# A change to a kernel

A Trainium2 kernel in raw Bass. Each change is traced through the code before it is run; then its result is given, and at the end why.

## The inputs

The reference program's inputs, by name, type and shape:

~~~text
x: float32 [16, 256, 512]
ctx_2048: float32 [16, 256, 512]
L0_attn_Wq: float32 [512, 1024]
L0_attn_Wk: float32 [512, 256]
L0_attn_Wv: float32 [512, 256]
L0_attn_Wo: float32 [1024, 512]
L0_attn_lambda_q1: float32 [32]
L0_attn_lambda_k1: float32 [32]
L0_attn_lambda_q2: float32 [32]
L0_attn_lambda_k2: float32 [32]
L0_attn_gn_w: float32 [1024]
L0_attn_gn_b: float32 [1024]
L0_xattn_QW: float32 [256, 256]
L0_xattn_Qb: float32 [256]
L0_xattn_KW: float32 [256, 256]
L0_xattn_Kb: float32 [256]
L0_xattn_VW: float32 [256, 256]
L0_xattn_Vb: float32 [256]
L0_ffn_router_w: float32 [64, 512]
L0_ffn_w1: float32 [64, 192, 512]
L0_ffn_v1: float32 [64, 192, 512]
L0_ffn_w2: float32 [64, 192, 512]
~~~

## The kernel

This version passes the check below. Parts that the changes do not touch are left out, as marked.

~~~python
import math
from contextlib import ExitStack
import numpy as np
import concourse.bass as bass
from concourse import mybir
FP32 = mybir.dt.float32
BF16 = mybir.dt.bfloat16
I32 = mybir.dt.int32
ALU = mybir.AluOpType
ACT = mybir.ActivationFunctionType
AX = mybir.AxisListType
P = 128
B, T, D = 16, 256, 512
H, KV, DH = 16, 4, 32
TT = T // P
KC = D // P
HD = 2 * DH
UNITS = H // 2
NQK = 2 * H * DH + 2 * KV * DH
NQKV = NQK + KV * HD
ROPE_PARTS = [(0, 512), (512, 512), (1024, 256)]
BANK = 512
EXPERTS, TOPK, FF, CAP = 64, 8, 192, 64
# ... lines 24 to 29 stand in the diff
MASKED = 1e30
STEPS = [0, 2, 10, 8, 9]
HALFWAY = [0, 2, 2, 4, 9]
SLOTS = 8
# ... lines 34 to 40 stand in the diff
             ("qT", [P, UNITS, T]), ("kT", [P, 2, T]), ("ex", [P, 2, 4, 3 * P]), ("diff", [P, 2, 2, 3 * P]),
             ("diffT", [P, 2, 2, 3 * P]), ("spare", [P, 2048]), ("v", [P, TT, KV * HD]), ("v_next", [P, TT, KV * HD]),
             ("pad", [P, 2048]),
             ("wo_sb", [P, UNITS, D]), ("oT", [P, UNITS, T]),
             ("wx_sb", [P, 3, TT, T]), ("ct", [P, TT, D]), ("xn2", [P, TT, D]), ("qx", [P, 2, D])]
AT, SLAB = {}, 0
for _name, _shape in SLAB_PLAN:
    AT[_name] = SLAB
# ... lines 49 to 52 left out
class Ring:
    def __init__(self, banks, names, before, lead, per, r):
        self.names, self.done, self.at = names, 0, {}
        before = dict(before)
        for n, name in enumerate(names):
# ... lines 58 to 64 left out
    def next(self, name):
        assert self.names[self.done] == name, (self.names[self.done], name)
        self.done += 1
        return self[name]
    def ended(self):
        assert self.done == len(self.names)
# ... lines 71 to 84 left out
class Round:
    BANKS = ([4, 5], [6, 7])
    def __init__(self, key, stages, used):
        self.key, self.stages, self.names = key, stages, turn_names(stages)
        self.before = [dict(u) for u in used[0]]
        self.lead = list(used[1])
        repeats = B - 3 if key == "loop" else 1
        for k, names in enumerate(self.names):
# ... lines 93 to 98 left out
    def at(self, r):
        r = r if self.key == "loop" else None
        return [Ring(self.BANKS[k], names, self.before[k], self.lead[k], len(names) // len(self.BANKS[k]), r)
                for k, names in enumerate(self.names)]
# ... lines 103 to 109 left out
class Place:
    def __init__(self, nc, slab, base):
        self.nc, self.slab, self.base = nc, slab, base
    def at(self, name, shape, offset):
        assert offset + 4 * math.prod(shape[1:]) <= self.slab, name
        return self.nc.alloc_sbuf_tensor_at(name, shape, FP32, offset=self.base + offset)
def build(nc, x, ctx, wqkv, wo, wx, wr, cols, tabs, wexp, out, table, toks):
    with ExitStack() as stack:
        psum = stack.enter_context(nc.psum_tensor("psum", [P, 8, BANK], FP32))
        base = (nc.sbuf_base + 31) // 32 * 32
        stack.enter_context(nc.sbuf_tensor("slab", [P, SLAB // 4], FP32))
        place = Place(nc, SLAB, base)
        w_slot = [place.at(f"w_slot{n}", [P, WPAIR], at) for n, at in enumerate(SLOT_AT)]
        w_in = [stack.enter_context(nc.semaphore(f"w_in{n}")) for n in range(SLOTS)]
        found = stack.enter_context(nc.sbuf_tensor("found", [EXPERTS, CAP], FP32))
        tab = stack.enter_context(nc.sbuf_tensor("tab", [P, TAB], FP32))
        with ExitStack() as st:
            attention(nc, st, psum, place, x, ctx, wqkv, wo, wx, wr, cols, tabs, wexp, out, table, found, tab, w_slot, w_in)
        with ExitStack() as st:
            experts(nc, st, psum, wexp, out, table, toks, found, tab, w_slot, w_in)
def alone(eng):
    eng.nop(nofuse=True)
def attention(nc, st, psum, place, x, ctx, wqkv, wo, wx, wr, cols, tabs, wexp, out, table, found, tab, w_slot, w_in):
    def sb(name, shape, dt=FP32):
        return st.enter_context(nc.sbuf_tensor(name, shape, dt))
    def sem(name):
        return st.enter_context(nc.semaphore(name))
    slab = {name: place.at(name, shape, AT[name]) for name, shape in SLAB_PLAN if name not in ("pad", "spare")}
    wqkv_sb, wo_sb, wx_sb = slab["wqkv_sb"], slab["wo_sb"], slab["wx_sb"]
    wr_sb = sb("wr_sb", [P, KC, EXPERTS])
    col = sb("col", [P, COLS])
    ident = tab[:, IDENT:IDENT + P]
# ... lines 142 to 147 left out
    keys = sb("keys", [EXPERTS, CAP + T])
# ... lines 149 to 152 left out
    x1 = sb("x1", [P, TT, D])
    kx, vx = sb("kx", [P, 2, D]), sb("vx", [P, 4, T])
    pr, prT = sb("pr", [P, 4, D]), sb("prT", [P, 4, D])
# ... lines 156 to 164 left out
    prob, rest, chosen, pexp, keyed = (sb(n, [P, TT, EXPERTS]) for n in ("prob", "rest", "chosen", "pexp", "keyed"))
    top = sb("top", [P, TT, TOPK])
    consts_in, later_in = sem("consts_in"), sem("later_in")
    wqkv_in = [sem(f"wqkv_in{n}") for n in range(3)]
    made = sem("made")
    zeroed, spare_done = sem("zeroed"), sem("spare_done")
    lam_exp = sem("lam_exp")
    x_in, ctx_in, x1_load = sem("x_in"), sem("ctx_in"), sem("x1_load")
    full = {n: sem(f"bank{n}_full") for n in range(4, 8)}
    free = {n: sem(f"bank{n}_free") for n in range(4, 8)}
    stats, ve_in, rooted, normed = ([sem(f"{n}_{m}") for m in ("first", "later")]
                                    for n in ("stats", "ve_in", "rooted", "normed"))
    k_roped, rope_sum = sem("k_roped"), sem("rope_sum")
    v_in = sem("v_in")
    head_full, head_low, head_done = ([sem(f"head{h}_{n}") for h in range(2)] for n in ("full", "low", "done"))
    share_in, shared, diff_in = sem("share_in"), sem("shared"), sem("diff_in")
    gstat, gdev_in, groot, gdone = sem("gstat"), sem("gdev_in"), sem("groot"), sem("gdone")
    xmax, xnorm = sem("xmax"), sem("xnorm")
    row_in, rmax_in = sem("row_in"), sem("rmax_in")
    sorted_in = sem("sorted_in")
    out_done, row_done = sem("out_done"), sem("row_done")
    step = [None] + [sem(f"step{n}") for n in range(1, 5)]
    def begin(eng, ring, name):
        bank, turn = ring.next(name)
        eng.wait_ge(free[bank], turn)
        return psum[:, bank, :], full[bank]
    def filled(eng, ring, name):
        bank, turn = ring[name]
        eng.wait_ge(full[bank], turn)
        return psum[:, bank, :], free[bank]
# ... lines 195 to 215 left out
    def _(sp):
        def rows_of(a, i):
            return a[bass.ds(i * T, T), :].rearrange("(t p) d -> p t d", p=P)
        sp.dma_start(tab[:, :], tabs).then_inc(consts_in, 16)
        sp.dma_start(xt[:, :, :], rows_of(x, 0)).then_inc(x_in, 16)
        sp.dma_start(col[:, :], cols).then_inc(consts_in, 16)
        for n in range(3):
            s = slice(n * BANK, (n + 1) * BANK)
            sp.dma_start(wqkv_sb[:, :, s], wqkv[:, :, s]).then_inc(wqkv_in[n], 16)
        for dst, src in ((wo_sb[:, :, :], wo), (wx_sb[:, :, :, :], wx), (wr_sb[:, :, :], wr)):
# ... lines 226 to 232 stand in the diff
            turns, sums = rd.at(r)
            if 3 in rd.stages:
                b = r - 1
                if not rd.first(3):
                    sp.wait_ge(out_done, 16 * b)
                    alone(sp)
                    sp.wait_ge(normed[1], 2 * TT * b)
                    alone(sp)
                sp.dma_start(x1[:, :, :], rows_of(x, b)).then_inc(x1_load, 16)
            if rd.key == B - 1:
                bank, turn = ROUNDS["loop"].at(B - 2)[0]["qT3"]
                sp.wait_ge(full[bank], turn)
                for n in range(3):
                    weights(n)
            if rd.key == B:
                bank, turn = ROUNDS[B - 1].at(B - 1)[1][f"pv{UNITS - 1}"]
                sp.wait_ge(full[bank], turn)
# ... lines 250 to 252 left out
                sp.wait_ge(full[bank], turn)
                weights(6)
                bank, turn = sums["vx1"]
                sp.wait_ge(full[bank], turn)
                weights(7)
            if 1 in rd.stages and more:
                sp.wait_ge(normed[0], TT * (r + 2))
                alone(sp)
                sp.dma_start(xt[:, :, :], rows_of(x, r + 2)).then_inc(x_in, 16)
            if 4 in rd.stages:
                sp.wait_ge(row_in, r - 1)
                alone(sp)
                sp.dma_start(rows_of(table, r - 2), row[:, :, :]).then_inc(row_done, 16)
            if 3 in rd.stages and 2 in rd.stages:
                bank, turn = sums["vx1"]
                sp.wait_ge(full[bank], turn)
                alone(sp)
                sp.dma_start(ct[:, :, :], rows_of(ctx, r)).then_inc(ctx_in, 16)
            if 3 in rd.stages:
                emptied(sp, sums, "h1")
                alone(sp)
                sp.dma_start(rows_of(out, r - 1), x1[:, :, :]).then_inc(out_done, 16)
# ... lines 275 to 277 left out
            body(r, ROUNDS["loop"])
        body(B - 2, ROUNDS["loop"], more=False)
        for r in range(B - 1, B + 2):
            body(r, ROUNDS[r])
        sp.wait_ge(out_done, 16 * B)
        sp.wait_ge(row_done, 16 * B)
    @block.gpsimd
# ... lines 285 to 291 stand in the diff
            turns, sums = rd.at(r)
            s1, s2, s3 = (n in rd.stages for n in (1, 2, 3))
            def root(later, b, n):
                k, per = 2 * later + n, (2 * TT if later else TT)
                pool.wait_ge(stats[later], b * per + (n + 1))
                alone(pool)
                nc.gpsimd.tensor_scalar(ve[:, k:k + 1], mv[:, k, 1:2], EPS, None, ALU.add).then_inc(ve_in[later], 1)
                pool.wait_ge(ve_in[later], b * per + (n + 1))
                nc.gpsimd.tensor_tensor(rstd[:, k:k + 1], ve[:, k:k + 1], half[:, 0:1], ALU.pow).then_inc(rooted[later], 1)
            def rope(k):
# ... lines 302 to 306 left out
                nc.gpsimd.tensor_tensor(qk[:, k // 3, lo:lo + n], rope1[:, k % 2, 0:n], rope2[:, k % 2, 0:n],
                                        ALU.add).then_inc(rope_sum, 1)
            def shares(j):
                pool.wait_ge(share_in, r * UNITS + (j + 1))
                alone(pool)
                for t in range(TT):
                    for h in range(2):
                        s, k = slice(t * P, P + 2 * t * P), 4 * t + 2 * h
                        ins = nc.gpsimd.tensor_scalar(ex[:, j % 2, 2 * h, s], ex[:, j % 2, 2 * h, s],
                                                      rden[:, j % 2, k:k + 1], None, ALU.mult)
                ins.then_inc(shared, 1)
# ... lines 318 to 350 left out
    def _(act):
        act.wait_ge(zeroed, 3)
        act.wait_ge(spare_done, 16)
        act.wait_ge(made, 3)
        nc.scalar.activation(lam[:, :], dots[:, :], ACT.Exp).then_inc(lam_exp, 1)
        def body(r, rd, part="ab"):
            turns, sums = rd.at(r)
            s1, s2, s3, s4 = (n in rd.stages for n in (1, 2, 3, 4))
            def exponentials(j, h):
                act.wait_ge(head_low[h], r * UNITS + (j + 1))
                for q in (2 * h, 2 * h + 1):
                    for t in range(TT):
                        s, k = slice(t * P, P + 2 * t * P), 4 * t + q
                        ins = nc.scalar.activation(ex[:, j % 2, q, s], psum[:, q, s], ACT.Exp,
                                                   bias=low[:, j % 2, k:k + 1], scale=-1.0,
                                                   accum_out=den[:, j % 2, k:k + 1])
                ins.then_inc(head_done[h], 1)
            def turned(j):
                for h in range(2):
                    ps, freed = filled(act, turns, f"dT{j}{h}")
                    nc.scalar.copy(diffT[:, j % 2, h, :], ps[:, 0:3 * P]).then_inc(freed, 1)
            def value(t):
                ps, freed = filled(act, sums, f"kv{t}")
                act.wait_ge(k_roped, (r + 1) * TT + (t + 1))
                nc.scalar.copy(v_next[:, t, :], ps[:, 256:512]).then_inc(freed, 1)
            def halves(ring, name, dst):
                ps, freed = filled(act, ring, name)
                nc.scalar.copy(dst, ps.rearrange("p (a b) -> p a b", a=dst.shape[1])).then_inc(freed, 1)
# ... lines 379 to 384 left out
            def context_weights(q):
                act.wait_ge(xmax, (r - 1) * 4 + (q + 1))
                bank, _ = sums[f"x{q}"]
                nc.scalar.activation(pr[:, q, :], psum[:, bank, :], ACT.Exp, bias=lowx[:, q:q + 1], scale=-1.0,
                                     accum_out=denx[:, q:q + 1]).then_inc(free[bank], 1)
            def route(t):
                act.wait_ge(rmax_in, (r - 2) * TT + (t + 1))
                bank, _ = sums[f"route{t}"]
                nc.scalar.activation(pexp[:, t, :], psum[:, bank, 0:EXPERTS], ACT.Exp, bias=rnm[:, t:t + 1],
# ... lines 394 to 406 left out
            def gap2():
                if s4:
                    act.wait_ge(sorted_in, (r - 2) * (2 * CAP // 8) + 1)
                    ps, freed = filled(act, turns, "keyT")
                    alone(act)
                    nc.scalar.copy(keys[:, CAP:CAP + T], ps[0:EXPERTS, 0:T]).then_inc(freed, 1)
# ... lines 413 to 470 left out
    def _(dve):
        vec = nc.vector
        dve.wait_ge(consts_in, 16 * 2)
        vec.tensor_tensor(prod[:, 0, :], col[:, LAM:LAM + DH], col[:, LAM + DH:LAM + 2 * DH], ALU.mult)
        vec.tensor_tensor(prod[:, 1, :], col[:, LAM + 2 * DH:LAM + 3 * DH], col[:, LAM + 3 * DH:LAM + 4 * DH],
                          ALU.mult).then_inc(made, 1)
        vec.tensor_scalar(gnw[:, :], col[:, GW:GW + UNITS], 1.0 - LAMBDA_INIT, None, ALU.mult)
        vec.tensor_scalar(gnb[:, :], col[:, GB:GB + UNITS], 1.0 - LAMBDA_INIT, None, ALU.mult)
        vec.tensor_copy(ident_b[:, :], ident)
        vec.tensor_scalar(neg_qb[:, :], col[:, QB:QB + 2], -1.0, None, ALU.mult)
        vec.tensor_copy(tri_b[:, :, :], tab[:, TRI:TRI + 2 * P].rearrange("p (a b) -> p a b", a=2)).then_inc(made, 1)
        dve.wait_ge(made, 2)
        vec.tensor_reduce(dots[:, :], prod[:, :, :], AX.X, ALU.add).then_inc(made, 1)
        vec.tensor_copy(keycol[:, :], tab[:, KEY0:KEY0 + TT]).then_inc(made, 1)
        dve.wait_ge(lam_exp, 1)
        vec.scalar_tensor_tensor(out=neglam[:, :], in0=lam[:, 1:2], scalar=LAMBDA_INIT, in1=lam[:, 0:1],
                                 op0=ALU.subtract, op1=ALU.subtract).then_inc(made, 1)
        dve.wait_ge(made, 5)
        dve.wait_ge(zeroed, 3)
        def body(r, rd, part="ab"):
# ... lines 491 to 494 left out
            def after(stage, ins):
                steps[stage] += 1
                ins.then_inc(step[stage], 1)
                dve.wait_ge(step[stage], batch[stage] * STEPS[stage] + steps[stage])
# ... lines 499 to 503 left out
            def normalise(later, n, src, dst):
                k, per = 2 * later + n, (2 * TT if later else TT)
                dve.wait_ge(rooted[later], batch[3 if later else 1] * per + (n + 1))
                vec.tensor_scalar(dst, src, mv[:, k, 0:1], rstd[:, k:k + 1], ALU.subtract, ALU.mult).then_inc(normed[later], 1)
            def halves(ring, name, dst):
                ps, freed = filled(dve, ring, name)
                vec.tensor_copy(dst, ps.rearrange("p (a b) -> p a b", a=dst.shape[1])).then_inc(freed, 1)
            def rope(k):
# ... lines 512 to 517 left out
                src = ps[:, 0:n].rearrange("p (g d) -> p g d", d=DH)
# ... lines 519 to 524 left out
                ins = vec.tensor_tensor(a, src, cos.unsqueeze(1).broadcast_to([P, g, DH]), ALU.mult)
                ins.then_inc(freed if part < 2 else k_roped, 1)
            def lowest(j, h):
                dve.wait_ge(head_full[h], (r * UNITS + (j + 1)) * 2)
                for t in range(TT):
                    at = 4 * t + 2 * h
                    ins = vec.tensor_reduce(low[:, j % 2, at:at + 2], psum[:, 2 * h:2 * h + 2, t * P:P + 2 * t * P],
                                            AX.X, ALU.min)
                ins.then_inc(head_low[h], 1)
            def reciprocals(j):
# ... lines 535 to 537 left out
                vec.tensor_scalar(cmul[:, j % 2, :], rd_[:, :, 1], neglam[:, 0:1], None, ALU.mult).then_inc(share_in, 1)
            def difference(j):
                dve.wait_ge(share_in, r * UNITS + (j + 1))
                dve.wait_ge(shared, r * UNITS + (j + 1))
                for t in range(TT):
                    for h in range(2):
                        s = slice(t * P, P + 2 * t * P)
                        ins = vec.scalar_tensor_tensor(out=diff[:, j % 2, h, s], in0=ex[:, j % 2, 2 * h + 1, s],
                                                       scalar=cmul[:, j % 2, 2 * t + h:2 * t + h + 1],
                                                       in1=ex[:, j % 2, 2 * h, s], op0=ALU.mult, op1=ALU.add)
                ins.then_inc(diff_in, 1)
# ... lines 549 to 563 left out
            def residual(t):
# ... lines 565 to 567 left out
                vec.tensor_tensor(x1[:, t, :], x1[:, t, :], ps, ALU.add).then_inc(freed, 1)
                emptied(dve, sums, f"wo{t}")
                measure(1, t, x1[:, t, :])
            def insert(n):
                b = (r - 2) * (2 * CAP // 8) + 1
                src, dst = keys[:, :], found[:, 8 * n:8 * n + 8]
# ... lines 574 to 578 left out
                vec.max(dst, src).then_inc(sorted_in, 1)
                dve.wait_ge(sorted_in, b + (2 * n + 1))
                alone(dve)
                if n < CAP // 8 - 1:
                    vec.match_replace(src, dst, src, 0.0).then_inc(sorted_in, 1)
                else:
                    vec.tensor_copy(keys[:, 0:CAP], found[:, :]).then_inc(sorted_in, 1)
            def choose():
# ... lines 587 to 599 left out
                for t in range(TT):
                    vec.tensor_scalar(keyed[:, t, :], chosen[:, t, :], keycol[:, t:t + 1], None, ALU.mult)
                    ins = vec.scalar_tensor_tensor(out=row[:, t, D:ROW], in0=prob[:, t, :], scalar=r8[:, t:t + 1],
                                                   in1=chosen[:, t, :], op0=ALU.mult, op1=ALU.mult)
                ins.then_inc(row_in, 1)
# ... lines 605 to 611 left out
            def lowest_context(*queries):
                if s3:
                    for q in queries:
                        ps, _ = filled(dve, sums, f"x{q}")
                        vec.tensor_reduce(lowx[:, q:q + 1], ps, AX.X, ALU.min).then_inc(xmax, 1)
            def mixed(t):
                if s3:
                    ps, freed = filled(dve, sums, f"h{t}")
                    vec.scalar_tensor_tensor(out=x1[:, t, :], in0=ps, scalar=col[:, VB + t:VB + t + 1],
                                             in1=x1[:, t, :], op0=ALU.add, op1=ALU.add).then_inc(freed, 1)
                    emptied(dve, sums, f"h{t}")
                    measure(1, TT + t, x1[:, t, :])
            def first_half():
                if s2:
                    lowest(0, 1)
                if s3:
                    ps, freed = filled(dve, sums, "gvar")
                    vec.tensor_scalar(gve[:, :], ps[:, 0:UNITS], EPS, None, ALU.add).then_inc(freed, 1)
                if s2:
                    lowest(1, 0)
                if s1:
                    dve.wait_ge(x_in, (r + 1) * 16 + 16)
                    for t in range(TT):
                        measure(0, t, xt[:, t, :])
                if s2:
                    reciprocals(0)
                if s1:
                    for t in range(TT):
                        normalise(0, t, xt[:, t, :], xn[:, t, :])
                if s3:
                    dve.wait_ge(groot, r)
                    after(3, vec.tensor_tensor(ga[:, :], grs[:, :], gnw[:, :], ALU.mult))
                    after(3, vec.tensor_tensor(gsq[:, :], gm[:, :], ga[:, :], ALU.mult))
                    after(3, vec.tensor_tensor(gb[:, :], gnb[:, :], gsq[:, :], ALU.subtract))
                    for j in range(UNITS):
                        ins = vec.tensor_scalar(oT[:, j, :], oT[:, j, :], ga[:, j:j + 1], gb[:, j:j + 1], ALU.mult, ALU.add)
                    ins.then_inc(gdone, 1)
                if s2:
                    lowest(1, 1)
                if s1:
                    halves(turns, "xnT1", xnT[:, 2:4, :])
                if s4:
                    for t in range(TT):
                        ps, _ = filled(dve, sums, f"route{t}")
                        after(4, vec.tensor_reduce(rmx[:, t:t + 1], ps[:, 0:EXPERTS], AX.X, ALU.max))
                        vec.tensor_scalar(rnm[:, t:t + 1], rmx[:, t:t + 1], -1.0, None, ALU.mult).then_inc(rmax_in, 1)
                if s2:
                    difference(0)
                    lowest(2, 0)
                    reciprocals(1)
                if s4:
                    choose()
                if s3:
                    residual(0)
# ... lines 666 to 694 left out
            if s3:
                emptied(dve, sums, "x3")
                after(3, vec.reciprocal(rdenx[:, :], denx[:, :]))
                for q in range(4):
                    vec.tensor_scalar(pr[:, q, :], pr[:, q, :], rdenx[:, q:q + 1], None, ALU.mult).then_inc(xnorm, 1)
# ... lines 700 to 709 left out
            if s2:
                emptied(dve, sums, f"pv{UNITS - 1}")
                alone(dve)
                for j in range(UNITS):
                    ins = vec.bn_aggr(gmv[:, j, :], go6[:, j, :])
                ins.then_inc(gstat, 1)
# ... lines 716 to 721 left out
            if s2:
# ... lines 723 to 727 left out
                vec.tensor_tensor(gdev[:, :], gsq[:, :], gmv[:, :, 1], ALU.add).then_inc(gdev_in, 1)
# ... lines 729 to 731 left out
        dve.wait_ge(sorted_in, B * (2 * CAP // 8) + 1)
    @block.tensor
    def _(pe):
# ... lines 735 to 738 left out
        def mm(out_, lhsT, rhs, start, stop):
            return nc.tensor.matmul(out_, lhsT, rhs, start=start, stop=stop)
        def body(r, rd):
            turns, sums = rd.at(r)
            s1, s2, s3, s4 = (n in rd.stages for n in (1, 2, 3, 4))
            def turn(name, pieces):
                ps, done = begin(pe, turns, name)
                for n, piece in enumerate(pieces):
                    ins = nc.tensor.transpose(ps[:, n * P:(n + 1) * P], piece, ident)
                ins.then_inc(done, 1)
            def product(name, groups, n=BANK):
                ps, done = begin(pe, sums, name)
                for g, pairs in enumerate(groups):
                    for k, (lhsT, rhs) in enumerate(pairs):
                        ins = mm(ps[:, g * n:(g + 1) * n], lhsT, rhs, k == 0, k == len(pairs) - 1)
                ins.then_inc(done, 1)
            def scores(pairs):
                maps = [(j, q) for j, h in pairs for q in (2 * h, 2 * h + 1)]
                for _, q in maps:
                    diagonal = psum[:, q, 0:4 * P].rearrange("p (a b) -> p a b", a=2)[:, :, 0:P]
                    nc.tensor.matmul(diagonal, ident_b[:, :], tri_b[:, :, :], start=True, stop=False, skip_group_check=True)
                for t in range(TT):
                    for j, q in maps:
                        rows, s = slice(DH * q, DH * q + DH), slice(t * P, P + 2 * t * P)
                        ins = nc.tensor.matmul(psum[:, q, s], qT[rows, j, t * P:(t + 1) * P], kT[rows, j // 4, 0:(t + 1) * P],
                                               start=False, stop=(t == 1), skip_group_check=True)
                        if t == 1:
                            ins.then_inc(head_full[q // 2], 1)
# ... lines 767 to 770 left out
            def weigh(j):
# ... lines 772 to 775 left out
                ps, done = begin(pe, sums, f"pv{j}")
                for k in range(TT):
                    for h in range(2):
                        g = 2 * (j // 4) + h
                        ins = nc.tensor.matmul(ps[h * HD:(h + 1) * HD, k * P:T], v[:, k, g * HD:(g + 1) * HD],
                                               diffT[:, j % 2, h, k * T:k * T + T - k * P], start=(k == 0), stop=(k == 1),
                                               skip_group_check=True)
                ins.then_inc(done, 1)
# ... lines 784 to 793 left out
            def turn_weights(q):
                pe.wait_ge(xnorm, (r - 1) * 4 + (q + 1))
                turn(f"pT{q}", [pr[:, q, k * P:(k + 1) * P] for k in range(4)])
# ... lines 797 to 802 left out
            def context_scores(q):
                ps, done = begin(pe, sums, f"x{q}")
                mm(ps, qx[:, 0, q * P:(q + 1) * P], kx[:, 0, :], True, False)
                mm(ps, qx[:, 1, q * P:(q + 1) * P], kx[:, 1, :], False, True).then_inc(done, 1)
            heads = tab[:, HEADS:HEADS + P]
# ... lines 808 to 813 left out
            def late(s):
                if s2 and 1 <= s <= UNITS:
                    turn_difference(s - 1)
            def turn_chunks(name, src):
                for n in range(2):
                    turn(f"{name}{n}", [src[:, t, c * P:(c + 1) * P] for c in (2 * n, 2 * n + 1) for t in range(TT)])
# ... lines 820 to 837 left out
            if s4:
                emptied(pe, turns, "rT0")
                emptied(pe, turns, "rT1")
                for t in range(TT):
                    product(f"route{t}", [[(rT[:, c, t * P:(t + 1) * P], wr_sb[:, c, :]) for c in range(KC)]], EXPERTS)
# ... lines 843 to 845 left out
            late(1)
# ... lines 847 to 849 left out
            if s4:
                pe.wait_ge(row_in, r - 1)
                ps, done = begin(pe, turns, "keyT")
                alone(pe)
                for t in range(TT):
                    ins = nc.tensor.transpose(ps[0:EXPERTS, t * P:(t + 1) * P], keyed[:, t, :], ident)
                ins.then_inc(done, 1)
# ... lines 857 to 860 left out
            late(2)
# ... lines 862 to 866 left out
            late(3)
# ... lines 868 to 874 left out
            late(4)
# ... lines 876 to 883 left out
            late(5)
# ... lines 885 to 890 left out
            late(6)
# ... lines 892 to 896 left out
            late(7)
# ... lines 898 to 911 left out
            late(8)
# ... lines 913 to 935 left out
def experts(nc, st, psum, wexp, out, table, toks, found, tab, w_slot, w_in):
    def sb(name, shape, dt=FP32):
        return st.enter_context(nc.sbuf_tensor(name, shape, dt))
    def sem(name):
        return st.enter_context(nc.semaphore(name))
    RINGS = 4
    ident = tab[:, IDENT:IDENT + P]
    sloti, low, high = (sb(n, [EXPERTS, CAP], I32) for n in ("sloti", "low_bits", "high_bits"))
    held = sb("held", [EXPERTS, CAP])
    rowf, rows_to = sb("rowf", [EXPERTS, 2, CAP]), sb("rows_to", [EXPERTS, 2, CAP])
# ... lines 946 to 953 stand in the diff
    eh = [sb(f"eh{n}", [P, FF]) for n in range(2)]
    sig, gate = ([sb(f"{name}{n}", [P, FF]) for n in range(2)] for name in ("sig", "gate"))
    g = [sb(f"g{n}", [P, 2 * P]) for n in range(2)]
    gT = [sb(f"gT{n}", [P, 2, P]) for n in range(2)]
    y = [sb(f"y{n}", [P, D]) for n in range(RINGS)]
    rows_in = sem("rows_in")
    from_turned, to_turned, from_in = sem("from_turned"), sem("to_turned"), sem("from_in")
    toks_out, toks_in, same_in, to_in = sem("toks_out"), sem("toks_in"), sem("same_in"), sem("to_in")
# ... lines 962 to 981 stand in the diff
        @block.gpsimd
        def _(pool):
            def fetch(k):
                if k >= RINGS:
                    pool.wait_ge(gx_turned, k - RINGS + 1)
                    pool.wait_ge(wcol_in, k - RINGS + 1)
# ... lines 988 to 1008 stand in the diff
            def tokens(k):
                act.wait_ge(gx_turned, k + 1)
                nc.scalar.copy(gxT[k % 2][:, :, :], turn_ps[k % 2].rearrange("p (c s) -> p c s", c=KC)).then_inc(gxT_in, 1)
            def exponential(k):
                act.wait_ge(hidden, k + 1)
# ... lines 1014 to 1025 stand in the diff
            for k in range(PAIRS):
                if k:
                    second_half(k - 1)
                if k + 1 < PAIRS:
                    exponential(k + 1)
                gated(k)
                if k + 2 < PAIRS:
                    tokens(k + 2)
            second_half(PAIRS - 1)
        @block.vector
        def _(dve):
            vec = nc.vector
            done = [0]
            def then(ins):
                done[0] += 1
                ins.then_inc(rows_in, 1)
                dve.wait_ge(rows_in, done[0])
            then(vec.tensor_scalar(sloti[:, :], found[:, :], -1.0, float(TOKENS), ALU.mult, ALU.add))
            then(vec.tensor_scalar(low[:, :], sloti[:, :], B - 1, 8, ALU.bitwise_and, ALU.logical_shift_left))
            then(vec.tensor_scalar(high[:, :], sloti[:, :], 4, T - 1, ALU.logical_shift_right, ALU.bitwise_and))
            then(vec.tensor_tensor(tmp[:, :], low[:, :], high[:, :], ALU.add))
            then(vec.tensor_scalar(held[:, :], found[:, :], 0.5, None, ALU.is_gt))
            then(vec.tensor_tensor(rowf[:, 0, :], tmp[:, :], held[:, :], ALU.mult))
            then(vec.tensor_copy(rowf[:, 1, :], rowf[:, 0, :]))
            spare = tab[0:EXPERTS, SPARE:SPARE + CAP]
            then(vec.tensor_tensor(tmp[:, :], spare, held[:, :], ALU.mult))
            then(vec.tensor_tensor(tmp[:, :], spare, tmp[:, :], ALU.subtract))
            then(vec.tensor_tensor(rows_to[:, 0, :], tmp[:, :], rowf[:, 0, :], ALU.add))
            then(vec.tensor_copy(rows_to[:, 1, :], rows_to[:, 0, :]))
            dve.wait_ge(from_turned, 1)
# ... lines 1056 to 1075 stand in the diff
                vec.tensor_copy(wcol[k % 2][0:CAP, :], gx[m][0:CAP, D + k:D + k + 1])
                vec.tensor_copy(wcol[k % 2][CAP:P, :], gx[m][CAP:P, D + PAIRS + k:D + PAIRS + k + 1]).then_inc(wcol_in, 1)
                dve.wait_ge(eh_in, k + 1)
                vec.tensor_scalar(sig[k % 2][:, :], eh[k % 2][:, :], 1.0, None, ALU.add).then_inc(moe_step, 1)
                dve.wait_ge(moe_step, 3 * k + 1)
                vec.reciprocal(gate[k % 2][:, :], sig[k % 2][:, :]).then_inc(moe_step, 1)
                dve.wait_ge(moe_step, 3 * k + 2)
                vec.tensor_tensor(sig[k % 2][:, :], h[:, 0:FF], gate[k % 2][:, :], ALU.mult).then_inc(moe_step, 1)
                dve.wait_ge(wcol_in, k + 1)
                dve.wait_ge(moe_step, 3 * k + 3)
                for lo, to, n in ((0, 0, FF), (P, FF, FF - P)):
# ... lines 1087 to 1102 stand in the diff
            halves = [slice(0, CAP), slice(CAP, P)]
            pe.wait_ge(rows_in, 7)
            nc.tensor.transpose(turn_ps[0][:, 0:EXPERTS], rowf[:, :, :].rearrange("e a s -> e (a s)"),
                                ident[0:EXPERTS, 0:EXPERTS]).then_inc(from_turned, 1)
            pe.wait_ge(rows_in, 11)
            nc.tensor.transpose(turn_ps[1][:, 0:EXPERTS], rows_to[:, :, :].rearrange("e a s -> e (a s)"),
                                ident[0:EXPERTS, 0:EXPERTS]).then_inc(to_turned, 1)
            def turn_tokens(k):
                pe.wait_ge(gx_in[k % RINGS], 16 * (k // RINGS + 1))
                for c in range(KC):
                    ins = nc.tensor.transpose(turn_ps[k % 2][:, c * P:(c + 1) * P], gx[k % RINGS][:, c * P:(c + 1) * P], ident)
                ins.then_inc(gx_turned, 1)
            def hidden_layer(k):
                w13 = w_slot[k % SLOTS][:, 0:W13].rearrange("p (h c f) -> p h c f", h=2, c=KC)
                pe.wait_ge(gxT_in, k + 1)
                pe.wait_ge(w_in[k % SLOTS], 16 * (k // SLOTS + 1))
                for c in range(KC):
                    for h, s in enumerate(halves):
                        ins = mm(hidden_ps[k % 2][s, :], gxT[k % 2][:, c, s], w13[:, h, c, :],
                                 start=(c == 0), stop=(c == KC - 1), skip_group_check=True)
                ins.then_inc(hidden, 1)
# ... lines 1124 to 1148 stand in the diff
            pe.wait_ge(same_in, 1)
            turn_tokens(1)
            for k in range(PAIRS):
                if k + 1 < PAIRS:
                    hidden_layer(k + 1)
                turn_gated(k)
                if k:
                    merge(k - 1)
# ... lines 1157 to 1163 stand in the diff
    tri = np.where(np.arange(P)[None, :] > np.arange(P)[:, None], MASKED, 0.0)
    tabs[:, TRI:TRI + 2 * P] = np.tile(tri, (1, 2))
    tabs[:, HEADS:HEADS + P] = np.kron(np.eye(P // HD), np.full((HD, HD), 1.0 / HD))
    inv = (1.0 / np.float32(10000.0) ** (np.arange(0, DH, 2, dtype=np.float32) / np.float32(DH))).astype(np.float32)
    angle = (np.arange(T, dtype=np.float32)[:, None] * inv[None, :]).astype(np.float32).astype(np.float64)
    for t in range(TT):
        a = angle[t * P:(t + 1) * P]
        cos, sin = np.concatenate([np.cos(a), np.cos(a)], 1), np.concatenate([-np.sin(a), np.sin(a)], 1)
        for n, by in enumerate((1.0, -SCALE)):
            at = (n * TT + t) * DH
            tabs[:, COS + at:COS + at + DH] = by * cos
            tabs[:, SIN + at:SIN + at + DH] = by * sin
# ... lines 1176 to 1182 stand in the diff
def kernel(x, ctx_2048, L0_attn_Wq, L0_attn_Wk, L0_attn_Wv, L0_attn_Wo, L0_attn_lambda_q1, L0_attn_lambda_k1,
           L0_attn_lambda_q2, L0_attn_lambda_k2, L0_attn_gn_w, L0_attn_gn_b, L0_xattn_QW, L0_xattn_Qb, L0_xattn_KW,
           L0_xattn_Kb, L0_xattn_VW, L0_xattn_Vb, L0_ffn_router_w, L0_ffn_w1, L0_ffn_v1, L0_ffn_w2):
    import concourse.bacc as bacc
    from concourse.bass_utils import run_bass_kernel_spmd
    heads = np.array([[4 * (2 * (j // 4) + h) + j % 4 for h in range(2)] for j in range(UNITS)]).reshape(-1)
    pairs = np.concatenate([np.arange(0, DH, 2), np.arange(1, DH, 2)])
    inner = np.concatenate([i * DH + pairs for i in range(2)])
    q_cols = (heads[:, None] * HD + inner[None, :]).reshape(-1)
    k_cols = (np.arange(KV)[:, None] * HD + inner[None, :]).reshape(-1)
    o_rows = (heads[:, None] * HD + np.arange(HD)[None, :]).reshape(-1)
    a = {k: np.asarray(w) for k, w in locals().items() if k.startswith("L0_")}
    def columns(v):
        return v.reshape(-1, P).T
    lams = np.concatenate([a[f"L0_attn_lambda_{n}"] for n in ("q1", "k1", "q2", "k2")])
    cols = np.concatenate([columns(a["L0_attn_gn_w"][o_rows]), columns(a["L0_attn_gn_b"][o_rows]),
                           columns(a["L0_xattn_Qb"]), columns(a["L0_xattn_Kb"]), columns(a["L0_xattn_Vb"]),
                           np.broadcast_to(lams, (P, 4 * DH))], axis=1)
    w13 = np.concatenate([a["L0_ffn_w1"], a["L0_ffn_v1"]], axis=1)
    w13 = w13.transpose(0, 2, 1).reshape(2, PAIRS, KC, P, 2 * FF).transpose(1, 3, 0, 2, 4)
    w2 = a["L0_ffn_w2"].reshape(2, PAIRS, FF, D)
    w2a = w2[:, :, :P].transpose(1, 2, 0, 3)
    w2b = w2[:, :, P:].transpose(1, 0, 2, 3)
    wexp = np.concatenate([w13.reshape(PAIRS, P, W13), w2a.reshape(PAIRS, P, W2A), w2b.reshape(PAIRS, P, W2B)], axis=2)
    arrays = {
        "x": np.asarray(x).reshape(TOKENS, D),
        "ctx": np.asarray(ctx_2048).reshape(TOKENS, D),
        "wqkv": chunks(np.concatenate([a["L0_attn_Wq"][:, q_cols], a["L0_attn_Wk"][:, k_cols], a["L0_attn_Wv"]], 1)),
        "wo": chunks(a["L0_attn_Wo"][o_rows]),
        "wx": np.stack([chunks(a[f"L0_xattn_{n}W"].T) for n in "QKV"], 1),
        "wr": chunks(a["L0_ffn_router_w"].T),
        "cols": cols,
        "tabs": constants(),
        "wexp": wexp,
    }
# ... lines 1218 to 1226 stand in the diff
~~~

## The check

Each version is built for the chip and then run in the instruction-level simulator with its race detector on. The run must end, and the outputs must be finite and agree with the reference within bounds. A version can fail by a data race, a semaphore race, a deadlock, NaN or inf, wrong values, a read of memory that it has not written, or a refusal by the build. The simulator fills memory that was never written with NaN and refuses most reads of bytes that still belong to an earlier tile.

## Change 1, to the kernel above

~~~diff
--- before.py
+++ after.py
@@ -24,6 +24,8 @@
 TOKENS = B * T
 ROW = D + EXPERTS
 PAIRS = EXPERTS // 2
+QUADS = PAIRS // 2
+SPARES = 2 * P
 LAMBDA_INIT = 0.8 - 0.6 * math.exp(0.0)
 EPS = 1e-5
 SCALE = 1.0 / math.sqrt(DH)
@@ -34,7 +36,7 @@
 W13, W2A, W2B = 2 * KC * 2 * FF, 2 * D, D
 WPAIR = W13 + W2A + W2B
 SLOT_BYTES = WPAIR * 4
-IDENT, TRI, HEADS, COS, SIN, KEY0, SPARE, SPCOL, TAB = 0, 128, 384, 512, 640, 768, 770, 834, 835
+IDENT, TRI, HEADS, COS, SIN, KEY0, SPARE, SPCOL, TAB = 0, 128, 384, 512, 640, 768, 770, 834, 836
 GW, GB, QB, KB, VB, LAM, COLS = 0, 8, 16, 18, 20, 22, 150
 SLAB_PLAN = [("wqkv_sb", [P, KC, NQKV]), ("xt", [P, TT, D]), ("xn", [P, TT, D]), ("xnT", [P, KC, T]),
              ("rope1", [P, 2, BANK]), ("rope2", [P, 2, BANK]), ("qk", [P, TT, NQK]),
@@ -226,7 +228,8 @@
             sp.dma_start(dst, src).then_inc(later_in, 16)
         sp.dma_start(ct[:, :, :], rows_of(ctx, 0)).then_inc(ctx_in, 16)
         sp.wait_ge(zeroed, 3)
-        sp.dma_start(out[TOKENS:TOKENS + 2 * CAP, :], pr[:, 0, :]).then_inc(spare_done, 16)
+        spare_rows = out[TOKENS:TOKENS + SPARES, :].rearrange("(n p) d -> p n d", p=P)
+        sp.dma_start(spare_rows, pr[:, 0:2, :]).then_inc(spare_done, 16)
         def weights(n):
             sp.dma_start(w_slot[n][:, :], wexp[n]).then_inc(w_in[n], 16)
         def body(r, rd, more=True):
@@ -285,7 +288,7 @@
     def _(pool):
         nc.gpsimd.memset(half[:, :], -0.5).then_inc(zeroed, 1)
         nc.gpsimd.memset(keys[:, :], 0.0).then_inc(zeroed, 1)
-        nc.gpsimd.memset(pr[:, 0, :], 0.0).then_inc(zeroed, 1)
+        nc.gpsimd.memset(pr[:, 0:2, :], 0.0).then_inc(zeroed, 1)
         pool.wait_ge(zeroed, 3)
         pool.sem_inc(sorted_in, 1)
         def body(r, rd, part="ab"):
@@ -946,8 +949,10 @@
     tmp = sb("tmp", [EXPERTS, CAP])
     from_idx, to_idx = sb("from_idx", [P, PAIRS], I32), sb("to_idx", [P, PAIRS], I32)
     to_f, moved, dup = (sb(n, [P, PAIRS]) for n in ("to_f", "moved", "dup"))
-    tokrow = sb("tokrow", [P, PAIRS, CAP])
-    same = sb("same", [P, PAIRS, CAP])
+    cross = sb("cross", [P, QUADS, 2, CAP])
+    same = [sb(f"same{n}", [P, QUADS, CAP]) for n in range(2)]
+    shifted = [sb(f"shifted{n}", [P, QUADS]) for n in range(3)]
+    seen = sb("seen", [P, QUADS])
     gx = [sb(f"gx{n}", [P, ROW]) for n in range(RINGS)]
     wcol = [sb(f"wcol{n}", [P, 1]) for n in range(2)]
     gxT = [sb(f"gxT{n}", [P, KC, P]) for n in range(2)]
@@ -962,20 +967,26 @@
     gx_in = [sem(f"gx_in{n}") for n in range(RINGS)]
     added, gx_turned, gxT_in, wcol_in = sem("added"), sem("gx_turned"), sem("gxT_in"), sem("wcol_in")
     hidden, eh_in, g_in, g_turned, gT_in = (sem(n) for n in ("hidden", "eh_in", "g_in", "g_turned", "gT_in"))
-    y_full, y_second, merged, y_in = (sem(n) for n in ("y_full", "y_second", "merged", "y_in"))
+    y_full, y_second, merged, crossed = (sem(n) for n in ("y_full", "y_second", "merged", "crossed"))
+    first_in, last_in = sem("first_in"), sem("last_in")
+    inner_in, cross_in = sem("inner_in"), sem("cross_in")
     moe_step = sem("moe_step")
     turn_ps = [psum[:, n, :] for n in range(2)]
     hidden_ps = [psum[:, 2 + n, 0:2 * FF] for n in range(2)]
-    gate_ps = [psum[:, 4 + n, 0:2 * P] for n in range(2)]
-    y_ps = [psum[:, 6 + n, :] for n in range(2)]
+    gate_ps = psum[:, 4, 0:2 * P]
+    y_ps = [psum[:, 5 + n, :] for n in range(3)]
     with nc.Block() as block:
         @block.sync
         def _(sp):
             sp.wait_ge(rows_in, 10)
-            sp.dma_start(toks, rows_to[0:PAIRS, 0, :]).then_inc(toks_out, 16)
-            sp.wait_ge(toks_out, 16)
-            everyone = toks.rearrange("k c -> (k c)").unsqueeze(0).broadcast_to([P - CAP, PAIRS * CAP])
-            sp.dma_start(tokrow[CAP:P, :, :].rearrange("p k c -> p (k c)"), everyone).then_inc(toks_in, 16)
+            for h in range(2):
+                for pp, to in enumerate((toks[0].rearrange("(q h c) -> h q c", h=2, c=CAP), toks[1].rearrange("(h q c) -> h q c", h=2, c=CAP))):
+                    src = rows_to[h * PAIRS:(h + 1) * PAIRS, 0, :]
+                    sp.dma_start(to[h], src[pp::2, :]).then_inc(toks_out, 16)
+            sp.wait_ge(toks_out, 64)
+            sp.dma_start(cross[:, :, :, :].rearrange("p q h c -> p (q h c)"), toks[0].unsqueeze(0).broadcast_to([P, PAIRS * CAP])).then_inc(toks_in, 16)
+            sp.dma_start(same[1][CAP:P, :, :].rearrange("p q c -> p (q c)"),
+                         toks[1, 0:QUADS * CAP].unsqueeze(0).broadcast_to([P - CAP, QUADS * CAP])).then_inc(toks_in, 16)
             for k in range(SLOTS, PAIRS):
                 sp.wait_ge(y_full, k - SLOTS + 1)
                 sp.dma_start(w_slot[k % SLOTS][:, :], wexp[k]).then_inc(w_in[k % SLOTS], 16)
@@ -988,21 +999,23 @@
                 nc.gpsimd.indirect_dma_start(
                     out=gx[k % RINGS][:, :], out_offset=None, in_=table,
                     in_offset=bass.IndirectOffsetOnAxis(ap=from_idx[:, k:k + 1], axis=0)).then_inc(gx_in[k % RINGS], 16)
-            def add(k):
-                pool.wait_ge(y_in, k + 1)
-                if k:
-                    pool.wait_ge(added, 16 * k)
+            def add(k, done):
+                pool.wait_ge(done, k // 2 + 1)
                 nc.gpsimd.indirect_dma_start(
                     out=out, out_offset=bass.IndirectOffsetOnAxis(ap=to_idx[:, k:k + 1], axis=0),
                     in_=y[k % RINGS][:, :], in_offset=None, compute_op=ALU.add).then_inc(added, 16)
             pool.wait_ge(from_in, 1)
             for k in range(RINGS):
                 fetch(k)
-            pool.wait_ge(to_in, 1)
-            for k in range(PAIRS):
-                if k + RINGS < PAIRS:
-                    fetch(k + RINGS)
-                add(k)
+            pool.wait_ge(to_in, 2)
+            for q in range(QUADS):
+                for k in (2 * q, 2 * q + 1):
+                    if k + RINGS < PAIRS:
+                        fetch(k + RINGS)
+                if q:
+                    pool.wait_ge(added, 32 * q)
+                add(2 * q + 1, last_in)
+                add(2 * q, first_in)
             pool.wait_ge(added, PAIRS * 16)
         @block.scalar
         def _(act):
@@ -1014,12 +1027,12 @@
                 nc.scalar.activation(eh[k % 2][:, :], hidden_ps[k % 2][:, 0:FF], ACT.Exp, scale=-1.0).then_inc(eh_in, 1)
             def gated(k):
                 act.wait_ge(g_turned, k + 1)
-                nc.scalar.copy(gT[k % 2][:, :, :], gate_ps[k % 2].rearrange("p (a s) -> p a s", a=2)).then_inc(gT_in, 1)
+                nc.scalar.copy(gT[k % 2][:, :, :], gate_ps.rearrange("p (a s) -> p a s", a=2)).then_inc(gT_in, 1)
             def second_half(k):
                 if k >= RINGS:
-                    act.wait_ge(added, 16 * (k - RINGS + 1))
+                    act.wait_ge(added, 32 * ((k - RINGS) // 2 + 1))
                 act.wait_ge(y_full, k + 1)
-                nc.scalar.copy(y[k % RINGS][CAP:P, :], y_ps[k % 2][CAP:P, :]).then_inc(y_second, 1)
+                nc.scalar.copy(y[k % RINGS][CAP:P, :], y_ps[k % 3][CAP:P, :]).then_inc(y_second, 1)
             tokens(0)
             exponential(0)
             tokens(1)
@@ -1056,20 +1069,38 @@
             vec.tensor_copy(from_idx[0:CAP, :], turn_ps[0][0:CAP, 0:PAIRS])
             vec.tensor_copy(from_idx[CAP:P, :], turn_ps[0][CAP:P, PAIRS:EXPERTS]).then_inc(from_in, 1)
             dve.wait_ge(to_turned, 1)
-            vec.tensor_copy(to_idx[0:CAP, :], turn_ps[1][0:CAP, 0:PAIRS])
+            vec.tensor_copy(to_f[0:CAP, :], turn_ps[1][0:CAP, 0:PAIRS])
             vec.tensor_copy(to_f[CAP:P, :], turn_ps[1][CAP:P, PAIRS:EXPERTS]).then_inc(same_in, 1)
             late = slice(CAP, P)
+            target = [to_f[:, :].rearrange("p (q n) -> p n q", n=2)[:, n, :] for n in range(2)]
+            index = [to_idx[:, :].rearrange("p (q n) -> p n q", n=2)[:, n, :] for n in range(2)]
             dve.wait_ge(same_in, 1)
-            dve.wait_ge(toks_in, 16)
-            vec.tensor_tensor(same[late, :, :], tokrow[late, :, :], to_f[late, :].unsqueeze(2).broadcast_to([P - CAP, PAIRS, CAP]),
-                              ALU.is_equal).then_inc(same_in, 1)
-            vec.tensor_scalar(moved[late, :], to_f[late, :], -1.0, tab[late, SPCOL:SPCOL + 1], ALU.mult, ALU.add).then_inc(same_in, 1)
-            dve.wait_ge(same_in, 3)
-            vec.tensor_reduce(dup[late, :], same[late, :, :], AX.X, ALU.max).then_inc(same_in, 1)
-            dve.wait_ge(same_in, 4)
-            vec.tensor_tensor(moved[late, :], moved[late, :], dup[late, :], ALU.mult).then_inc(same_in, 1)
-            dve.wait_ge(same_in, 5)
-            vec.tensor_tensor(to_idx[late, :], to_f[late, :], moved[late, :], ALU.add).then_inc(to_in, 1)
+            dve.wait_ge(toks_in, 32)
+            def equal(dst, tokens, rows, n):
+                held_by = target[n][rows, :].unsqueeze(2).broadcast_to(list(tokens.shape))
+                return vec.tensor_tensor(dst, tokens, held_by, ALU.is_equal)
+            step = [0]
+            def then_dup(ins):
+                step[0] += 1
+                ins.then_inc(inner_in, 1)
+                dve.wait_ge(inner_in, step[0])
+            def moved_where(flags, rows, n, dst, away):
+                then_dup(vec.tensor_scalar(away[rows, :], target[n][rows, :], -1.0, tab[rows, SPCOL + n:SPCOL + n + 1], ALU.mult, ALU.add))
+                then_dup(vec.tensor_tensor(away[rows, :], away[rows, :], flags, ALU.mult))
+                return vec.tensor_tensor(dst, target[n][rows, :], away[rows, :], ALU.add)
+            vec.tensor_copy(index[0][0:CAP, :], target[0][0:CAP, :])
+            equal(same[0][late, :, :], cross[late, :, 0, :], late, 0).then_inc(cross_in, 1)
+            equal(same[1][late, :, :], same[1][late, :, :], late, 1).then_inc(cross_in, 1)
+            dve.wait_ge(cross_in, 2)
+            then_dup(vec.tensor_reduce(dup[late, 0:QUADS], same[0][late, :, :], AX.X, ALU.max))
+            then_dup(vec.tensor_reduce(dup[late, QUADS:PAIRS], same[1][late, :, :], AX.X, ALU.max))
+            moved_where(dup[late, 0:QUADS], late, 0, index[0][late, :], shifted[0]).then_inc(to_in, 1)
+            then_dup(moved_where(dup[late, QUADS:PAIRS], late, 1, target[1][late, :], shifted[1]))
+            everyone = cross[:, :, :, :].rearrange("p q h c -> p q (h c)")
+            equal(everyone, everyone, slice(0, P), 1).then_inc(cross_in, 1)
+            dve.wait_ge(cross_in, 3)
+            then_dup(vec.tensor_reduce(seen[:, :], everyone, AX.X, ALU.max))
+            moved_where(seen[:, :], slice(0, P), 1, index[1][:, :], shifted[2]).then_inc(to_in, 1)
             def silu(k):
                 h, m = hidden_ps[k % 2], k % RINGS
                 dve.wait_ge(gx_in[m], 16 * (k // RINGS + 1))
@@ -1087,16 +1118,23 @@
                     ins = vec.scalar_tensor_tensor(out=g[k % 2][:, to:to + n], in0=h[:, FF + lo:FF + lo + n], scalar=wcol[k % 2][:, 0:1],
                                                    in1=sig[k % 2][:, lo:lo + n], op0=ALU.mult, op1=ALU.mult)
                 ins.then_inc(g_in, 1)
-            def first_half(k):
+            def last_pair(k):
                 dve.wait_ge(merged, k + 1)
-                vec.tensor_copy(y[k % RINGS][0:CAP, :], y_ps[k % 2][0:CAP, :]).then_inc(y_in, 1)
+                vec.tensor_copy(y[k % RINGS][0:CAP, :], y_ps[k % 3][0:CAP, :]).then_inc(last_in, 1)
+            def first_pair(q):
+                k = 2 * q
+                dve.wait_ge(crossed, q + 1)
+                vec.tensor_copy(y[k % RINGS][:, :], y_ps[k % 3]).then_inc(first_in, 1)
             silu(0)
             for k in range(PAIRS):
+                if k >= 3 and k % 2:
+                    first_pair((k - 3) // 2)
                 if k + 1 < PAIRS:
                     silu(k + 1)
-                if k:
-                    first_half(k - 1)
-            first_half(PAIRS - 1)
+                if k and (k - 1) % 2:
+                    last_pair(k - 1)
+            last_pair(PAIRS - 1)
+            first_pair(QUADS - 1)
         @block.tensor
         def _(pe):
             mm = nc.tensor.matmul
@@ -1124,25 +1162,32 @@
             def turn_gated(k):
                 pe.wait_ge(g_in, k + 1)
                 for a in range(2):
-                    ins = nc.tensor.transpose(gate_ps[k % 2][:, a * P:(a + 1) * P], g[k % 2][:, a * P:(a + 1) * P], ident)
+                    ins = nc.tensor.transpose(gate_ps[:, a * P:(a + 1) * P], g[k % 2][:, a * P:(a + 1) * P], ident)
                 ins.then_inc(g_turned, 1)
             def output_layer(k):
                 w2a = w_slot[k % SLOTS][:, W13:W13 + W2A].rearrange("p (h d) -> p h d", h=2)
                 w2b = w_slot[k % SLOTS][:, W13 + W2A:WPAIR]
                 pe.wait_ge(gT_in, k + 1)
-                if k >= 2:
-                    pe.wait_ge(y_in, k - 1)
+                if k >= 3:
+                    pe.wait_ge((first_in, last_in)[(k - 3) % 2], (k - 3) // 2 + 1)
                 for h, s in enumerate(halves):
-                    mm(y_ps[k % 2][s, :], gT[k % 2][:, 0, s], w2a[:, h, :], start=True, stop=False, skip_group_check=True)
+                    mm(y_ps[k % 3][s, :], gT[k % 2][:, 0, s], w2a[:, h, :], start=True, stop=False, skip_group_check=True)
                 for h, s in enumerate(halves):
-                    ins = mm(y_ps[k % 2][s, :], gT[k % 2][s, 1, s], w2b[s, :], start=False, stop=(h == 1), skip_group_check=True)
+                    ins = mm(y_ps[k % 3][s, :], gT[k % 2][s, 1, s], w2b[s, :], start=False, stop=(h == 1), skip_group_check=True)
                 ins.then_inc(y_full, 1)
             def merge(k):
                 pe.wait_ge(y_second, k + 1)
-                if k == 0:
-                    pe.wait_ge(same_in, 2)
-                mm(y_ps[k % 2][0:CAP, :], same[CAP:P, k, :], y[k % RINGS][CAP:P, :], start=False, stop=True,
+                if k < 2:
+                    pe.wait_ge(cross_in, k + 1)
+                mm(y_ps[k % 3][0:CAP, :], same[k % 2][CAP:P, k // 2, :], y[k % RINGS][CAP:P, :], start=False, stop=True,
                    skip_group_check=True).then_inc(merged, 1)
+            def across(q):
+                k = 2 * q
+                if q == 0:
+                    pe.wait_ge(cross_in, 3)
+                pe.wait_ge(last_in, q + 1)
+                mm(y_ps[k % 3], cross[:, q, :, :].rearrange("p h c -> p (h c)"), y[(k + 1) % RINGS][:, :], start=False, stop=True,
+                   skip_group_check=True).then_inc(crossed, 1)
             pe.wait_ge(from_in, 1)
             turn_tokens(0)
             hidden_layer(0)
@@ -1157,7 +1202,10 @@
                 if k + 2 < PAIRS:
                     turn_tokens(k + 2)
                 output_layer(k)
+                if k and (k - 1) % 2:
+                    across((k - 1) // 2)
             merge(PAIRS - 1)
+            across(QUADS - 1)
 def constants():
     tabs = np.zeros((P, TAB), np.float32)
     tabs[:, IDENT:IDENT + P] = np.eye(P)
@@ -1176,7 +1224,9 @@
         tabs[:, KEY0 + t] = TOKENS - B * (t * P + np.arange(P))
     tabs[:, SPARE:SPARE + CAP] = TOKENS + np.arange(CAP)
     tabs[PAIRS:EXPERTS, SPARE:SPARE + CAP] += CAP
-    tabs[:, SPCOL] = TOKENS + np.arange(P)
+    tabs[1:EXPERTS:2, SPARE:SPARE + CAP] += P
+    for n in range(2):
+        tabs[:, SPCOL + n] = TOKENS + n * P + np.arange(P)
     return tabs
 def chunks(w):
     return np.ascontiguousarray(w.reshape(-1, P, w.shape[-1]).transpose(1, 0, 2))
@@ -1218,9 +1268,9 @@
     arrays = {k: np.ascontiguousarray(v) for k, v in arrays.items()}
     nc = bacc.Bacc("TRN2", target_bir_lowering=False, num_devices=1)
     args = [nc.dram_tensor(k, v.shape, FP32, kind="ExternalInput").ap() for k, v in arrays.items()]
-    out = nc.dram_tensor("out", (TOKENS + 2 * CAP, D), FP32, kind="ExternalOutput").ap()
+    out = nc.dram_tensor("out", (TOKENS + SPARES, D), FP32, kind="ExternalOutput").ap()
     table = nc.dram_tensor("table", (TOKENS, ROW), FP32, kind="Internal").ap()
-    toks = nc.dram_tensor("toks", (PAIRS, CAP), FP32, kind="Internal").ap()
+    toks = nc.dram_tensor("toks", (2, PAIRS * CAP), FP32, kind="Internal").ap()
     build(nc, *args, out, table, toks)
     r = run_bass_kernel_spmd(nc, [arrays], core_ids=[0])
     return r.results[0]["out"][:TOKENS].reshape(B, T, D)
~~~

### Trace

1. Hunks in order.
 - Constants: QUADS=16, SPARES=256; TAB goes 835→836.
 - Sync start: 256 spare rows of `out` are zeroed from `pr[:, 0:2, :]`; the Pool memset widens to match.
 - Expert tiles: `cross` [P,16,2,64], `same` as two [P,16,64], `shifted` ×3, `seen`; `tokrow` goes.
 - Semaphores: `y_in` gives way to `crossed`, `first_in`, `last_in`, `inner_in`, `cross_in`. Gate output has bank 4; y has banks 5, 6, 7.
 - Sync: four stores into `toks`, two broadcast loads.
 - Pool: adds go in twos, odd pair first. ACT: `second_half` waits in 32s.
 - DVE: new duplicate search; `last_pair`, `first_pair`.
 - PE: k%3 banks, `merge`, `across`.
 - Constants and DRAM shapes: spare rows by parity, SPCOL+1, `toks` (2, 2048).

2. Spare rows. `pr` is [P,4,D], so 0:2 is legal, and the memset covers both. The store waits `zeroed` 3; ACT waits `spare_done` 16 before its first instruction, hence before rewriting `pr`. `(n p) d -> p n d` covers 256 rows.

3. Table stores. `rows_in` reaches 10 on `rows_to[:, 0, :]` (rowf are 6 and 7, the tmp pair 8 and 9). `src` has 32 rows, `src[pp::2]` 16 rows; `to[h]` is [16,64]. The partition step 2 lies in dim 0, where the DMA page puts partitions. toks[0] is [q][h][c] of even pairs, toks[1] is [h][q][c] of odd pairs; the four footprints are disjoint. `toks_out` 64 is the total of all four, so it implies all landed. Loads: `cross` 2048 values on all partitions, `same[1][CAP:P]` 1024 values, namely h=0 of odd pairs. DVE waits `toks_in` 32, again the total.

4. DVE search. Could a read be stale? The wait on `same_in` 1 covers both in-order copies into `to_f`. `equal` takes [64,16,64] against a broadcast of `target[n][late]`; both SBUF inputs start at partition 64. `same[0]` is ready at `cross_in` 1, `same[1]` (in place, same element addresses) at 2. Each reduce and each step of `moved_where` passes through `then_dup`, which waits. The odd late targets are rewritten into `target[1][late]` and waited before `equal(everyone, ...)`. That overwrites `cross`, whose earlier reader was waited by `cross_in` 2. It is [128,16,128], gives `cross_in` 3, waited before `seen`. `index[0]` is written in early rows by the copy and late rows by the first `moved_where`; `index[1]` in all rows. `to_in` 2 is the last instruction, so `to_idx` is whole.

5. Are the sums right? In quad q, `merge(2q)` adds late rows onto early rows with the same token; the late one goes to row TOKENS+p. `merge(2q+1)` does likewise, with TOKENS+128+p. `across` adds each odd row whose target appears among the even pair's 128 slots; such odd rows go to TOKENS+128+p. If the even pair holds the token twice, both even rows receive it, but the late one is bound for a spare row, so `out` gets it once. An odd late duplicate has a spare target before comparison, so it is not added twice. Do empty slots match by accident? Even experts' empties are TOKENS+64h+c, odd experts' are 128 higher through `tabs[1:EXPERTS:2, ...] += P`; pair k holds experts k and 32+k, of equal parity. A moved row p takes exactly its own slot's spare number, so targets are unique within each DMA.

6. Two accumulates in flight: `add(2q+1)` and `add(2q)` have no wait on `added` between them. The DMA page warns that overlapping accumulates lose writes. By step 5 every odd target found in the even set was moved, and spare ranges are disjoint, so no byte is shared. The next quad waits `added` 32q, all adds so far. Only a detector that takes the whole of `out` for each scatter would object; the page's hazard concerns the same bytes.

7. PE order.
 - k=0: hidden 1, gate 0, output 0 (bank 5).
 - k=1: hidden 2, gate 1, merge 0 (`cross_in` 1), output 1 (bank 6).
 - k=2: hidden 3, gate 2, merge 1, tokens 4, output 2 (bank 7), across 0 with `last_in` 1.
 - DVE k=2: silu 3, needing hidden 3 (issued), then last_pair 1 on `merged` 2. So across 0 proceeds. DVE k=3 starts with first_pair 0 on `crossed` 1.
 - PE k=3: output 3 into bank 5 waits `first_in` 1, available. k=4: output 4 into bank 6 waits `last_in` 1.
 - k=30: `last_in` 14, already given. k=31: `first_in` 15 from first_pair 14 at DVE k=31, needing across 14 at PE k=30.
 - Tail: merge 31, last_pair 31, across 15, first_pair 15. Counts are 16 and 16.

8. Gate bank 4 is single. turn_gated(k+1) follows output_layer(k), which waited `gT_in` k+1, so ACT's read has ended. No collision.

9. Y banks. ACT reads the late half before `y_second`; merge waits it, and across comes later. DVE reads follow `merged` or `crossed`. `start=True` in output_layer touches quadrants 0-1 and 2-3 separately; merge and across find set bits and add. No other first matmul enters that bank until its consumer has read it.

10. Y ring. second_half(4) waits `added` 32, meaning adds 0 and 1; add 0 follows across 0, so the read of `y[1]` is over too. second_half(6) waits 64, second_half(31) waits 448, quads 0 to 13. first_pair rewrites the late rows of `y[2q]` after merge read them: PE completes in order before `crossed`. add(2q+1) gets the late rows through y_second→merged→last_in.

11. Pool deadlock? q=0: fetch 4 and 5 need `gx_turned` 2 and `wcol_in` 2, then `last_in` 1. PE k=2 needs tokens 4, fetched. For general q, `last_in` q+1 needs tokens 2q+4, while fetches reach 2q+5 first. fetch(2q+5) needs silu(2q+1), DVE trip 2q, which no add of quad q blocks. ACT's second_half(2q+4) comes later. No cycle.

12. Space. Slab 153600, found and tab about 3.6 KB, expert tiles about 49.9 KB: near 207.1 KB against about 212,800 bytes, over 5 KiB spare. The experts' growth is some 256 bytes; tab's 4 bytes stay within the same 32-byte padding. Semaphores grow by four.

13. Weighing. No fault was found on the printed lines. The riskiest new access is the pair of unordered accumulating scatters onto `out`; `moved_where(seen[:, :], slice(0, P), 1, index[1][:, :], shifted[2])` keeps their rows apart. The next is the strided stores into `toks`, closed by `sp.wait_ge(toks_out, 64)`. The forecast is a pass, with a data race report on `out` as the main alternative.

Verdict before the run: it passes the check (chance of passing: 80 in 100).

### Result

The version passed the check. It also gave the right result on a Trainium2 chip.

## Why change 1 passed

A near version failed with a data race:

~~~text
RaceCondition: Single-core race (core 0)
WRITE(shifted) without proper synchronization with prior op READ(shifted) which is DVE instruction #3313, but this WRITE is only synchronized with DVE instructions through #3312.
Prior Instruction I-6402 : DVE TensorTensor wait:S[inner_in]>=4 out=[dt.int32@to_idx_set+2048:[[32, 64], [2, 16]]] in=[dt.float32@to_f_set+2048:[[32, 64], [2, 16]], dt.float32@shifted_set+1024:[[16, 64], [1, 16]]] op=AluOpType.add  update:S[to_in]++1
[cut]
~~~

From that version to this one:

~~~diff
--- before.py
+++ after.py
@@ -952,5 +952,6 @@
     cross = sb("cross", [P, QUADS, 2, CAP])
     same = [sb(f"same{n}", [P, QUADS, CAP]) for n in range(2)]
-    shifted, seen = sb("shifted", [P, QUADS]), sb("seen", [P, QUADS])
+    shifted = [sb(f"shifted{n}", [P, QUADS]) for n in range(3)]
+    seen = sb("seen", [P, QUADS])
     gx = [sb(f"gx{n}", [P, ROW]) for n in range(RINGS)]
     wcol = [sb(f"wcol{n}", [P, 1]) for n in range(2)]
@@ -1084,8 +1085,8 @@
                 ins.then_inc(inner_in, 1)
                 dve.wait_ge(inner_in, step[0])
-            def moved_where(flags, rows, n, dst):
-                then_dup(vec.tensor_scalar(shifted[rows, :], target[n][rows, :], -1.0, tab[rows, SPCOL + n:SPCOL + n + 1], ALU.mult, ALU.add))
-                then_dup(vec.tensor_tensor(shifted[rows, :], shifted[rows, :], flags, ALU.mult))
-                return vec.tensor_tensor(dst, target[n][rows, :], shifted[rows, :], ALU.add)
+            def moved_where(flags, rows, n, dst, away):
+                then_dup(vec.tensor_scalar(away[rows, :], target[n][rows, :], -1.0, tab[rows, SPCOL + n:SPCOL + n + 1], ALU.mult, ALU.add))
+                then_dup(vec.tensor_tensor(away[rows, :], away[rows, :], flags, ALU.mult))
+                return vec.tensor_tensor(dst, target[n][rows, :], away[rows, :], ALU.add)
             vec.tensor_copy(index[0][0:CAP, :], target[0][0:CAP, :])
             equal(same[0][late, :, :], cross[late, :, 0, :], late, 0).then_inc(cross_in, 1)
@@ -1094,11 +1095,11 @@
             then_dup(vec.tensor_reduce(dup[late, 0:QUADS], same[0][late, :, :], AX.X, ALU.max))
             then_dup(vec.tensor_reduce(dup[late, QUADS:PAIRS], same[1][late, :, :], AX.X, ALU.max))
-            moved_where(dup[late, 0:QUADS], late, 0, index[0][late, :]).then_inc(to_in, 1)
-            then_dup(moved_where(dup[late, QUADS:PAIRS], late, 1, target[1][late, :]))
+            moved_where(dup[late, 0:QUADS], late, 0, index[0][late, :], shifted[0]).then_inc(to_in, 1)
+            then_dup(moved_where(dup[late, QUADS:PAIRS], late, 1, target[1][late, :], shifted[1]))
             everyone = cross[:, :, :, :].rearrange("p q h c -> p q (h c)")
             equal(everyone, everyone, slice(0, P), 1).then_inc(cross_in, 1)
             dve.wait_ge(cross_in, 3)
             then_dup(vec.tensor_reduce(seen[:, :], everyone, AX.X, ALU.max))
-            moved_where(seen[:, :], slice(0, P), 1, index[1][:, :]).then_inc(to_in, 1)
+            moved_where(seen[:, :], slice(0, P), 1, index[1][:, :], shifted[2]).then_inc(to_in, 1)
             def silu(k):
                 h, m = hidden_ps[k % 2], k % RINGS
~~~

The place that could most easily have broken is the scratch of `moved_where`. Its first two instructions go through `then_dup`, which waits on `inner_in`. Its third, the add, is returned. The first call gives that add only `.then_inc(to_in, 1)`, and Vector waits for nothing before the second call's `tensor_scalar` writes scratch.

In the near version all three calls used one `shifted`. The message names the prior op: the TensorTensor add into `to_idx`, waiting `inner_in` 4 (two reduces, then the two scratch steps) and updating `to_in`, is instruction #3313. The later WRITE was synchronized only through #3312. The message is cut before any second instruction; likely it is the second call's `tensor_scalar`. The rule comes from the message: between two such Vector instructions, a write needs a synchronised order after the earlier read, even on the same engine.

Here the calls write `shifted[0]`, `shifted[1]` and `shifted[2]`, so no later instruction overwrites what the unwaited add reads. The second call's add is itself wrapped in `then_dup`. The other overwrites are ordered: the earlier read of `cross` is waited by `dve.wait_ge(cross_in, 2)`, and `same[1]` is rewritten in place by the instruction that reads it.

The two unordered scatters are kept on separate rows by the `seen` move and the spare rows offset by P. The DMA page's lost-update hazard concerns the same bytes. The change also gave the right result on a chip; the near version on a chip is not run.

The trace in hindsight. The row analysis in steps 5 and 6 and the trips in step 7 carried the forecast, but the reuse of scratch in `moved_where` was never tested. Step 4 is false: "each step of `moved_where` passes through `then_dup`, which waits". Two of its three steps do; the first and third calls' adds only increment `to_in`. That missed gap is the one the near version fell into.

Step 11 is false: "`last_in` q+1 needs tokens 2q+4". `merge(2q+1)` precedes `turn_tokens(2q+4)` in its trip, so it needs tokens through 2q+3; `across(q)` needs 2q+4. Its conclusion stands.

The pass settles step 13's doubt about a race report on `out`. Step 12's 32-byte padding is a guess.

To carry over. When a helper with shared scratch is called repeatedly on one engine, check its last reader: if the returned instruction signals another semaphore without a wait, the next call's first write needs its own bytes, a wait or an explicit drain.
